# A change to a kernel

A Trainium2 kernel in Tile for eight cores. Each change is traced through the code before it is run; then its result is given, and at the end why.

## The inputs

From the reference program:

~~~python
kernel_name = 'mk_seq_preln_d1_jaxref_r4_edf942'
_drawn_inputs = setup_float32
def setup_float32(seed: int=0):
    np.random.seed(seed)
    _w = jnp.asarray
    def _L0_attn_setup():
        import jax, jax.numpy as jnp
        import numpy as np
        import math
        B, S, D = (8, 512, 256)
        def _trunc_normal(key, shape, fan_in, fan_out):
            std = math.sqrt(2.0 / (fan_in + fan_out))
            return jax.random.truncated_normal(key, -3.0, 3.0, shape, jnp.float32) * std
        key = jax.random.key(0)
        kx, kq, kk, kv, ko = jax.random.split(key, 5)
        return {'in_features': jax.random.normal(kx, (B, S, D), jnp.float32), 'Wq': _trunc_normal(kq, (D, D), D, D), 'Wk': _trunc_normal(kk, (D, D), D, D), 'Wv': _trunc_normal(kv, (D, D), D, D), 'Wo': _trunc_normal(ko, (D, D), D, D)}
    _L0_attn_in = _L0_attn_setup()
    def _L0_ffn_setup():
        import jax, jax.numpy as jnp
        import numpy as np
        E = 8
        D = 256
        H = 512
        TOP_K = 2
        key = jax.random.key(0)
        k_x, k_g, k_w1, k_w2 = jax.random.split(key, 4)
        B, S = (4, 512)
        inp = {'input': jax.random.normal(k_x, (B, S, D), dtype=jnp.float32), 'Wg': jax.random.normal(k_g, (D, E), dtype=jnp.float32) * 0.02, 'W1': jax.random.normal(k_w1, (E, D, H), dtype=jnp.float32) * 0.02, 'b1': jnp.zeros((E, H), dtype=jnp.float32), 'W2': jax.random.normal(k_w2, (E, H, D), dtype=jnp.float32) * 0.02, 'b2': jnp.zeros((E, D), dtype=jnp.float32)}
        return inp
    _L0_ffn_in = _L0_ffn_setup()
    _d = {'L0_attn_in_features': _L0_attn_in['in_features'], 'L0_attn_Wq': _L0_attn_in['Wq'], 'L0_attn_Wk': _L0_attn_in['Wk'], 'L0_attn_Wv': _L0_attn_in['Wv'], 'L0_attn_Wo': _L0_attn_in['Wo'], 'L0_ffn_Wg': _L0_ffn_in['Wg'], 'L0_ffn_W1': _L0_ffn_in['W1'], 'L0_ffn_b1': _L0_ffn_in['b1'], 'L0_ffn_W2': _L0_ffn_in['W2'], 'L0_ffn_b2': _L0_ffn_in['b2']}
    _x0 = _d['L0_attn_in_features']
    _d['L0_attn_in_features'] = jax.random.normal(jax.random.fold_in(jax.random.key(0), 1), (1, 4096, 256), dtype=_x0.dtype)
    del _x0
    return _d
def setup_float32(seed=0):
    import zlib
    import numpy as np
    out = dict(_drawn_inputs(seed))
    spreads = {'L0_ffn_b1': (0.0, 0.365), 'L0_ffn_b2': (0.0, 0.1)}
    factors = {}
    for name, (base, spread) in spreads.items():
        noise = np.random.default_rng([zlib.crc32(name.encode()), seed]).standard_normal(out[name].shape)
        drawn = base * np.exp(spread * noise) if base else spread * noise
        out[name] = jnp.asarray(drawn.astype(out[name].dtype))
    for name, factor in factors.items():
        out[name] = (out[name] * factor).astype(out[name].dtype)
    return out
def setup_inputs():
    return {k: jnp.asarray(v).astype(jnp.bfloat16) for k, v in setup_float32(0).items()}
~~~

## The kernel

This version passes the check below.

~~~python
import contextlib
import ml_dtypes
import numpy as np
import concourse.bass as bass
import concourse.tile as tile
from concourse import bass_isa, mybir
BF = mybir.dt.bfloat16
F32 = mybir.dt.float32
I32 = mybir.dt.int32
U32 = mybir.dt.uint32
ACT = mybir.ActivationFunctionType
ALU = mybir.AluOpType
AX = mybir.AxisListType
EPS = 1e-5
SCALE = 1.0 / 16.0
CAP = 56
BOUND = 70.0
def input_shard_spec():
    return {}
def kernel(tc, ins, outs):
    nc = tc.nc
    x = ins["L0_attn_in_features"][0]
    out = outs[0][0]
    pid = nc.sync.partition_id()
    p = np.arange(128)[:, None]
    mask_np = np.stack([(8 * (p % 16) + p // 16 <= 8 * np.arange(16)[None, :] + c) for c in range(8)])
    mask_tab = nc.inline_tensor(mask_np.astype(ml_dtypes.bfloat16), name="mask_tab")
    cb_np = np.concatenate(
        [
            np.eye(128),
            (p < np.arange(128)[None, :]).astype(np.float64),
            np.broadcast_to(np.arange(1, CAP + 1)[None, :], (128, CAP)),
            np.broadcast_to(np.arange(8)[None, :], (128, 8)),
        ],
        axis=1,
    )
    cb_tab = nc.inline_tensor(cb_np.astype(ml_dtypes.bfloat16), name="cb_tab")
    st = contextlib.ExitStack()
    with st:
        const = st.enter_context(tc.sbuf_pool(name="const", bufs=1))
        work = st.enter_context(tc.sbuf_pool(name="work", bufs=3))
        ptp = st.enter_context(tc.sbuf_pool(name="ptp", bufs=4))
        ps_s = st.enter_context(tc.psum_pool(name="ps_s", bufs=3))
        ps_o = st.enter_context(tc.psum_pool(name="ps_o", bufs=1))
        ps_t = st.enter_context(tc.psum_pool(name="ps_t", bufs=3))
        xq = const.tile([128, 4, 256], BF, name="xq")
        xqv = x.rearrange("(j p c) d -> p j c d", p=128, c=8)
        for js in (slice(0, 1), slice(1, 4)):
            nc.sync.dma_start(out=xq[:, js].unsqueeze(2), in_=xqv[:, js, bass.ds(pid, 1), :])
        EN = mybir.EngineType
        order = tc.manual_schedule(engines={EN.PE, EN.Pool})
        order.__enter__()
        start = tc.manual_schedule(engines={EN.PE, EN.Pool, EN.DVE, EN.Activation})
        start.__enter__()
        epst = const.tile([128, 1], F32, name="epst")
        nc.vector.memset(epst[:], EPS)
        dummy = const.tile([128, 1], F32, name="dummy")
        nc.scalar.activation(dummy[:], epst[:], ACT.Sqrt)
        cb = const.tile([128, 128 + 128 + CAP + 8], BF, name="cb")
        nc.scalar.dma_start(out=cb[:], in_=cb_tab[:, :])
        wts = {n: const.tile([128, 2, 256], BF, name=n) for n in ("Wq", "Wk", "Wv", "Wo")}
        def load_w(eng, n):
            eng.dma_start(out=wts[n][:], in_=ins["L0_attn_" + n].rearrange("(t p) d -> p t d", p=128))
        load_w(nc.scalar, "Wq")
        load_w(nc.scalar, "Wk")
        mask = const.tile([128, 16], BF, name="mask")
        nc.sync.dma_start(out=mask[:], in_=mask_tab[bass.ds(pid, 1), :, :].rearrange("o p i -> (o p) i"))
        ident = cb[:, 0:128]
        upper = cb[:, 128:256]
        iota_c = cb[:, 256:256 + CAP]
        iota8 = cb[:, 256 + CAP:264 + CAP]
        wg = const.tile([128, 2, 8], BF, name="wg")
        nc.sync.dma_start(out=wg[:], in_=ins["L0_ffn_Wg"].rearrange("(t p) e -> p t e", p=128))
        b1r = const.tile([32, 128], BF, name="b1r")
        nc.sync.dma_start(out=b1r[:], in_=ins["L0_ffn_b1"].rearrange("e (t p) -> (e t) p", p=128))
        load_w(nc.sync, "Wv")
        load_w(nc.sync, "Wo")
        w1 = const.tile([128, 8, 2, 512], BF, name="w1")
        w2 = const.tile([128, 8, 4, 256], BF, name="w2")
        w1v = ins["L0_ffn_W1"].rearrange("e (t p) h -> p e t h", p=128)
        w2v = ins["L0_ffn_W2"].rearrange("e (t p) d -> p e t d", p=128)
        xnq = [const.tile([128, 256], BF, name="xnq%d" % j) for j in range(4)]
        xnqT = [const.tile([128, 16, 2, 8], BF, name="xnqT%d" % j) for j in range(4)]
        vn = [const.tile([128, 8, 256], BF, name="vn%d" % j) for j in range(4)]
        xnT = [const.tile([128, 8, 256], BF, name="xnT%d" % j) for j in range(4)]
        qT = [const.tile([128, 2, 256], BF, name="qT%d" % h) for h in range(2)]
        res = [const.tile([128, 256], BF, name="res%d" % j) for j in range(4)]
        late = [const.tile([128, 8, 256], BF, name="late%d" % j) for j in range(4)]
        flags = const.tile([1, 8, 8], F32, name="flags")
        every = [const.tile([128, 8, 256], BF, name="every%d" % j) for j in range(4)]
        cc = st.enter_context(tc.collective(replica_groups=[list(range(8))], shared_outs=[v[:] for v in vn + xnT + every + late + [flags]], sems=17))
        mhalf = const.tile([128, 4], F32, name="mhalf")
        nc.gpsimd.memset(mhalf[:], -0.5)
        def rsqrt(y, v, n):
            ve = work.tile([128, n], F32, name="nv%d" % n)
            nc.vector.tensor_scalar(out=ve[:], in0=v, scalar1=EPS, scalar2=None, op0=ALU.add)
            nc.gpsimd.tensor_tensor(out=y, in0=ve[:], in1=mhalf[:, 0:n], op=ALU.pow)
        def ln(dst, src, js):
            n = len(js)
            stats = work.tile([128, n, 6], F32, name="stats%d" % n)
            mv = work.tile([128, n, 2], F32, name="mv%d" % n)
            rstd = work.tile([128, n], F32, name="rstd%d" % n)
            for i, j in enumerate(js):
                nc.vector.bn_stats(out=stats[:, i, :], in_=src(j))
                nc.vector.bn_aggr(out=mv[:, i, :], in_=stats[:, i, :])
            rsqrt(rstd[:], mv[:, :, 1], n)
            for i, j in enumerate(js):
                nc.vector.tensor_scalar(out=dst(j), in0=src(j), scalar1=mv[:, i, 0:1], scalar2=rstd[:, i:i + 1], op0=ALU.subtract, op1=ALU.mult)
        warm = const.tile([128, 512], BF, name="warm")
        nc.vector.memset(warm[:], 0.0)
        pw = ps_s.tile([128, 512], F32, name="pw", tag="s")
        def warm_up(n):
            for _ in range(n):
                nc.tensor.matmul(pw[:], lhsT=warm[:, 0:128], rhs=warm[:], start=True, stop=True)
        warm_up(6)
        stats = const.tile([128, 4, 6], F32, name="statsq")
        mv = const.tile([128, 4, 2], F32, name="mvq")
        std = const.tile([128, 4], F32, name="stdq")
        rstd = const.tile([128, 4], F32, name="rstdq")
        M = const.tile([128, 2, 256], BF, name="M")
        def stat(j):
            nc.vector.bn_stats(out=stats[:, j, :], in_=xq[:, j, :])
        def aggr(j):
            nc.vector.bn_aggr(out=mv[:, j, :], in_=stats[:, j, :])
        def root(js):
            nc.scalar.activation(std[:, js], mv[:, js, 1], ACT.Sqrt, bias=epst[:])
        def norm(j):
            nc.vector.tensor_scalar(out=xnq[j][:], in0=xq[:, j, :], scalar1=mv[:, j, 0:1], scalar2=rstd[:, j:j + 1], op0=ALU.subtract, op1=ALU.mult)
        def turn(j):
            pt = ps_t.tile([128, 2, 128], BF, name="ptq", tag="t")
            for a in range(2):
                nc.tensor.transpose(pt[:, a, :], xnq[j][:, 128 * a:128 * a + 128], ident)
            nc.vector.tensor_copy(xnqT[j][:].rearrange("p b k a -> p k a b"), pt[:].rearrange("p k (a b) -> p k a b", b=16))
            nc.vector.memset(xnq[j][:, 255:256], 1.0)
        def send_keys(j):
            inc = cc.remote_dma_broadcast_einops(xnT[j][:], xnqT[j][:].rearrange("p b k a -> p (b k a)"), remote_sem=cc.sems[j], repeat="R p f -> S p R f")
            cc.wait_inc(cc.sems[j], inc, acquire=[xnT[j][:]])
            inc = cc.remote_dma_broadcast_einops(
                vn[j][:], xnq[j][:], remote_sem=cc.sems[4 + j], repeat="R (a b) d -> S (R b) a d", sizes=dict(a=8, b=16)
            )
            cc.wait_inc(cc.sems[4 + j], inc, acquire=[vn[j][:]])
        def query(j):
            pt = ps_t.tile([128, 2, 128], F32, name="ptq2", tag="t")
            for a in range(2):
                for k in range(2):
                    nc.tensor.matmul(pt[:, a, :], lhsT=M[:, k, 128 * a:128 * a + 128], rhs=xnqT[j][:, :, k, :].rearrange("p b a -> p a b"), start=(k == 0), stop=(k == 1))
            nc.scalar.copy(qT[j // 2][:, :, 128 * (j % 2):128 * (j % 2) + 128], pt[:])
        pm_ = ps_t.tile([128, 2, 256], F32, name="pm_", tag="t")
        for a in range(2):
            for k in range(2):
                nc.tensor.matmul(pm_[:, a, :], lhsT=wts["Wq"][:, k, 128 * a:128 * a + 128], rhs=wts["Wk"][:, k, :], start=(k == 0), stop=(k == 1))
        warm_up(3)
        stat(0)
        aggr(0)
        root(slice(0, 1))
        stat(1)
        aggr(1)
        root(slice(1, 2))
        nc.scalar.copy(M[:], pm_[:])
        nc.scalar.activation(dummy[:], epst[:], ACT.Exp)
        for j in (0, 1):
            nc.vector.reciprocal(rstd[:, j:j + 1], std[:, j:j + 1])
            norm(j)
        for j in (0, 1):
            turn(j)
            send_keys(j)
        query(0)
        query(1)
        stat(2)
        stat(3)
        aggr(2)
        aggr(3)
        nc.vector.tensor_scalar(out=std[:, 2:4], in0=mv[:, 2:4, 1], scalar1=EPS, scalar2=None, op0=ALU.add)
        nc.gpsimd.tensor_tensor(out=rstd[:, 2:4], in0=std[:, 2:4], in1=mhalf[:, 2:4], op=ALU.pow)
        warm_up(5)
        norm(2)
        norm(3)
        wvl = const.tile([128, 2, 1], F32, name="wvl")
        wvd = const.tile([128, 2, 256], BF, name="wvd")
        Wov = const.tile([128, 2, 257], BF, name="Wov")
        WoT = const.tile([128, 2, 256], BF, name="WoT")
        b1t = const.tile([128, 32], F32, name="b1t")
        nb1 = const.tile([128, 32], F32, name="nb1")
        def make_wov0():
            ptw = ps_t.tile([128, 2, 256], BF, name="ptw", tag="t")
            for a in range(2):
                for b in range(2):
                    nc.tensor.transpose(ptw[:, a, 128 * b:128 * b + 128], wts["Wo"][:, b, 128 * a:128 * a + 128], ident)
            nc.vector.tensor_copy(WoT[:], ptw[:])
        def make_wov1():
            pt = ps_t.tile([128, 2, 256], F32, name="ptv", tag="t")
            for a in range(2):
                for k in range(2):
                    nc.tensor.matmul(pt[:, a, :], lhsT=wvd[:, k, 128 * a:128 * a + 128], rhs=WoT[:, k, :], start=(k == 0), stop=(k == 1))
            nc.vector.tensor_copy(Wov[:, :, 0:256], pt[:])
            nc.gpsimd.memset(Wov[:, 0, 256:257], 0.0)
            nc.gpsimd.tensor_copy(Wov[:, 1, 256:257], ident[:, 127:128])
            ptb = ps_t.tile([128, 32], BF, name="ptb", tag="t")
            nc.tensor.transpose(ptb[:], b1r[:], ident[:32, :32])
            nc.vector.tensor_copy(b1t[:], ptb[:])
            nc.gpsimd.tensor_scalar(out=nb1[:], in0=b1t[:], scalar1=-1.0, scalar2=None, op0=ALU.mult)
        ones = const.tile([128, 128], BF, name="ones")
        nc.gpsimd.memset(ones[:], 1.0)
        over = const.tile([128, 36], BF, name="over")
        flag = const.tile([1, 8], F32, name="flag")
        flagf = const.tile([1, 8], F32, name="flagf")
        flagi = const.tile([1, 1], I32, name="flagi")
        def check_queries(h):
            qsq = work.tile([128, 2, 256], BF, name="qsq")
            nc.gpsimd.tensor_tensor(out=qsq[:], in0=qT[h][:], in1=qT[h][:], op=ALU.mult)
            yield
            pn = ps_t.tile([128, 2], F32, name="pn", tag="t")
            for t in range(2):
                for k in range(2):
                    nc.tensor.matmul(pn[:, t:t + 1], lhsT=qsq[:, k, 128 * t:128 * t + 128], rhs=ones[:, 0:1], start=(k == 0), stop=(k == 1))
            nc.vector.tensor_scalar(out=over[:, 2 * h:2 * h + 2], in0=pn[:], scalar1=BOUND * BOUND, scalar2=None, op0=ALU.is_gt)
            yield
        def send_flags():
            pf = ps_t.tile([128, 36], F32, name="pf", tag="t")
            nc.tensor.matmul(pf[:], lhsT=ones[:], rhs=over[:], start=True, stop=True)
            nc.vector.reduce_max(flag[:, 0:1], pf[0:1, :], axis=AX.X)
            nc.gpsimd.tensor_copy(flag[:, 1:8], flag[:, 0:1].to_broadcast([1, 7]))
            inc = cc.remote_dma_broadcast_einops(flags[:], flag[:], remote_sem=cc.sems[12], repeat="R p f -> S p R f")
            cc.wait_inc(cc.sems[12], inc, acquire=[flags[:]])
        def read_flags():
            nc.gpsimd.tensor_tensor(out=flagf[:, 0:4], in0=flags[:, 0:4, 0], in1=flags[:, 4:8, 0], op=ALU.add)
            nc.gpsimd.tensor_tensor(out=flagf[:, 4:6], in0=flagf[:, 0:2], in1=flagf[:, 2:4], op=ALU.add)
            nc.gpsimd.tensor_tensor(out=flagf[:, 6:7], in0=flagf[:, 4:5], in1=flagf[:, 5:6], op=ALU.add)
            nc.gpsimd.tensor_scalar(out=flagi[:], in0=flagf[:, 6:7], scalar1=0.0, scalar2=None, op0=ALU.is_gt)
        OT = [const.tile([128, 2, 256], BF, name="OT%d" % h) for h in range(2)]
        o = {}
        marks = {}
        def qk(h, g):
            c0 = max(0, 16 * (g - 16 * h))
            diag = g >= 16 * h
            if g == 0:
                o[h] = [ps_o.tile([128, 256], F32, name="oacc%d" % d, tag="o%d" % d) for d in range(2)]
            s = ps_s.tile([128, 2, 256], F32, name="s")
            for gi in range(2):
                a, b = divmod(g + gi, 8)
                for k in range(2):
                    mm = nc.tensor.matmul(s[:, gi, c0:], lhsT=xnT[a][:].rearrange("p r (b f) -> p (r b) f", f=16)[:, :, 8 * k + b], rhs=qT[h][:, k, c0:], start=(k == 0), stop=(k == 1))
                    marks.setdefault((h, g), mm)
            pT = ptp.tile([128, 2, 256], BF, name="pT")
            nc.scalar.activation(pT[:, :, c0:], s[:, :, c0:], ACT.Exp, scale=SCALE)
            if diag:
                for gi in range(2):
                    cs = c0 + 16 * gi
                    with tc.high_priority() if h == 1 else contextlib.nullcontext():
                        nc.vector.tensor_mul(pT[:, gi, cs:cs + 16], pT[:, gi, cs:cs + 16], mask[:])
            return pT
        def pv(h, g, pT):
            c0 = max(0, 16 * (g - 16 * h))
            diag = g >= 16 * h
            last = 14
            for gi in range(2):
                cs = c0 + (16 * gi if diag else 0)
                for d in range(2):
                    nc.tensor.matmul(o[h][d][:, cs:], lhsT=vn[(g + gi) // 8][:, (g + gi) % 8, 128 * d:128 * d + 128], rhs=pT[:, gi, cs:], start=(g + gi == 0), stop=(g == last and gi == 1))
            if g == last:
                nc.vector.tensor_copy(OT[h][:, 0, :], o[h][0][:])
                nc.scalar.copy(OT[h][:, 1, :], o[h][1][:])
        x2 = [const.tile([128, 2, 256], F32, name="x2_%d" % h) for h in range(2)]
        xn2 = [const.tile([128, 2, 256], BF, name="xn2_%d" % h) for h in range(2)]
        G = [const.tile([128, 2, 8, CAP], BF, name="G%d" % h) for h in range(2)]
        ST = [const.tile([128, 2, 4, 128], BF, name="ST%d" % h) for h in range(2)]
        Y = const.tile([128, 4, 2, 256], BF, name="Y")
        htb = [const.tile([128, 4, 2, 64], BF, name="ht%d" % i) for i in range(8)]
        Gsb = [const.tile([128, 4, 2, 64], BF, name="Gs%d" % i) for i in range(4)]
        xg = [const.tile([128, 2, 4, 4, CAP], BF, name="xg%d" % h) for h in range(2)]
        def route_stages(h):
            v = {}
            def project(t):
                pt = ps_t.tile([128, 257], F32, name="pj", tag="t")
                for k in range(2):
                    nc.tensor.matmul(pt[:], lhsT=OT[h][:, k, 128 * t:128 * t + 128], rhs=Wov[:, k, :], start=(k == 0), stop=(k == 1))
                rs = work.tile([128, 1], F32, name="rs")
                nc.vector.reciprocal(rs[:], pt[:, 256:257])
                nc.vector.scalar_tensor_tensor(out=x2[h][:, t, :], in0=pt[:, 0:256], scalar=rs[:], in1=xq[:, 2 * h + t, :], op0=ALU.mult, op1=ALU.add)
                if t == 1:
                    ln(lambda j: xn2[h][:, j, :], lambda j: x2[h][:, j, :], [0, 1])
            def transposes():
                pt = ps_t.tile([128, 2, 2, 128], BF, name="ptx", tag="t")
                for t in range(2):
                    for k in range(2):
                        nc.tensor.transpose(pt[:, k, t, :], xn2[h][:, t, 128 * k:128 * k + 128], ident)
                v["xT"] = work.tile([128, 2, 2, 128], BF, name="xT")
                nc.vector.tensor_copy(v["xT"][:], pt[:])
            def logits():
                pl = ps_t.tile([128, 2, 8], F32, name="pl", tag="t")
                for t in range(2):
                    for k in range(2):
                        nc.tensor.matmul(pl[:, t, :], lhsT=v["xT"][:, k, t, :], rhs=wg[:, k, :], start=(k == 0), stop=(k == 1))
                lg = pl
                m8 = work.tile([128, 2, 8], F32, name="m8")
                i8 = work.tile([128, 2, 8], U32, name="i8")
                for t in range(2):
                    nc.vector.max(out=m8[:, t, :], in_=lg[:, t, :])
                    nc.vector.max_index(out=i8[:, t, :], in_max=m8[:, t, :], in_values=lg[:, t, :])
                oh = work.tile([128, 2, 2, 8], F32, name="oh")
                for t in range(2):
                    nc.vector.tensor_tensor(out=oh[:, t], in0=iota8.unsqueeze(1).to_broadcast([128, 2, 8]), in1=i8[:, t, 0:2].unsqueeze(2).to_broadcast([128, 2, 8]), op=ALU.is_equal)
                mk = work.tile([128, 2, 8], BF, name="mk")
                nc.vector.tensor_add(mk[:], oh[:, :, 0, :], oh[:, :, 1, :])
                v.update(m8=m8, oh=oh, mk=mk)
            def slots():
                pp = ps_t.tile([128, 2, 8], F32, name="pp", tag="t")
                nc.tensor.matmul(pp[:], lhsT=upper, rhs=v["mk"][:], start=True, stop=True)
                pm = work.tile([128, 2, 8], BF, name="pm")
                nc.vector.scalar_tensor_tensor(out=pm[:], in0=pp[:], scalar=1.0, in1=v["mk"][:], op0=ALU.add, op1=ALU.mult)
                nc.gpsimd.tensor_scalar(out=over[:, 4 + 16 * h:20 + 16 * h], in0=pm[:].rearrange("p t e -> p (t e)"), scalar1=float(CAP), scalar2=None, op0=ALU.is_gt)
                m8, oh = v["m8"], v["oh"]
                dl = work.tile([128, 2], F32, name="dl")
                nc.vector.tensor_sub(dl[:], m8[:, :, 1], m8[:, :, 0])
                z = work.tile([128, 2], F32, name="z")
                nc.scalar.activation(z[:], dl[:], ACT.Exp)
                s1 = work.tile([128, 2], F32, name="s1")
                s2 = work.tile([128, 2], F32, name="s2")
                nc.vector.tensor_scalar(out=s1[:], in0=z[:], scalar1=1.0, scalar2=None, op0=ALU.add)
                nc.vector.reciprocal(s1[:], s1[:])
                nc.vector.tensor_mul(s2[:], s1[:], z[:])
                v.update(s1=s1, s2=s2)
                for t in range(2):
                    nc.vector.tensor_tensor(out=G[h][:, t], in0=iota_c.unsqueeze(1).to_broadcast([128, 8, CAP]), in1=pm[:, t].unsqueeze(2).to_broadcast([128, 8, CAP]), op=ALU.is_equal)
            def scores():
                oh = v["oh"]
                scb = work.tile([128, 2, 8], BF, name="scb")
                sa = work.tile([128, 2, 8], F32, name="sa")
                sb = work.tile([128, 2, 8], F32, name="sb")
                nc.gpsimd.tensor_tensor(out=sa[:], in0=oh[:, :, 0, :], in1=v["s1"][:].unsqueeze(2).to_broadcast([128, 2, 8]), op=ALU.mult)
                nc.gpsimd.tensor_tensor(out=sb[:], in0=oh[:, :, 1, :], in1=v["s2"][:].unsqueeze(2).to_broadcast([128, 2, 8]), op=ALU.mult)
                nc.gpsimd.tensor_tensor(out=scb[:], in0=sa[:], in1=sb[:], op=ALU.add)
                v["scb"] = scb
                v["Gs"] = []
                for t in range(2):
                    Gs = Gsb[2 * h + t]
                    Gv = G[h][:, t].rearrange("p (k u) c -> p k u c", u=2)
                    sv = scb[:, t].rearrange("p (k u) -> p k u", u=2)
                    for u in range(2):
                        nc.gpsimd.tensor_tensor(out=Gs[:, :, u ^ t, 0:CAP], in0=Gv[:, :, u, :], in1=sv[:, :, u:u + 1].to_broadcast([128, 4, CAP]), op=ALU.mult)
                        nc.gpsimd.tensor_copy(Gs[:, :, u ^ t, CAP:CAP + 2], sv[:, :, u:u + 1].to_broadcast([128, 4, 2]))
                    v["Gs"].append(Gs)
            def gather(t):
                for k in range(2):
                    pg = ps_s.tile([128, 4, 2, CAP], F32, name="pg", tag="s")
                    nc.tensor.matmul(pg[:], lhsT=xn2[h][:, t, 128 * k:128 * k + 128], rhs=G[h][:, t], start=True, stop=True)
                    dst = xg[h][:, k, :, 0:4:3, :] if t == 0 else xg[h][:, k, :, 1:3, :]
                    nc.scalar.copy(dst, pg[:])
            def scatter(t):
                ptS = ps_t.tile([128, 4, 128], BF, name="ptS", tag="t")
                for k in range(4):
                    nc.tensor.transpose(ptS[:, k, :], v["Gs"][t][:, k].rearrange("p u c -> p (u c)"), ident)
                nc.scalar.copy(ST[h][:, t], ptS[:])
            def urgent(f, *args):
                with tc.high_priority():
                    f(*args)
            return v, [
                lambda: urgent(project, 0), lambda: urgent(project, 1), lambda: urgent(transposes), lambda: urgent(logits), lambda: urgent(slots), scores,
                lambda: gather(0), lambda: gather(1), lambda: scatter(0), lambda: scatter(1),
            ]
        po, hts = {}, {}
        for z in htb + Gsb:
            nc.gpsimd.memset(z[:], 0.0)
        nc.gpsimd.memset(Y[:], 0.0)
        b2v = ins["L0_ffn_b2"].rearrange("(o k t) d -> o k t d", o=1, t=2)
        for t in range(2):
            nc.sync.dma_start(out=Y[64 * t + CAP + 1:64 * t + CAP + 2, :, 0, :], in_=b2v[:, :, t, :])
            nc.sync.dma_start(out=Y[64 * t + CAP + 1:64 * t + CAP + 2, :, 1, :], in_=b2v[:, :, 1 - t, :])
        def up(i):
            h, e = divmod(i, 8)
            k, u = divmod(e, 2)
            ht = htb[e]
            ph = ps_s.tile([128, 4, 2, CAP], F32, name="ph", tag="s")
            for m in range(4):
                for d in range(2):
                    nc.tensor.matmul(ph[:, m], lhsT=w1[:, e, d, 128 * m:128 * m + 128], rhs=xg[h][:, d, k, 2 * u:2 * u + 2, :], start=(d == 0), stop=(d == 1))
            nc.vector.tensor_tensor(out=ht[:, :, :, 0:CAP], in0=ph[:], in1=nb1[:, 4 * e:4 * e + 4].unsqueeze(2).unsqueeze(3).to_broadcast([128, 4, 2, CAP]), op=ALU.max)
            hts[i] = ht
        def b1_slots():
            for e in range(8):
                nc.gpsimd.tensor_copy(htb[e][:, :, :, CAP:CAP + 1], b1t[:, 4 * e:4 * e + 4].unsqueeze(2).unsqueeze(3).to_broadcast([128, 4, 2, 1]))
        def down(i):
            h, e = divmod(i, 8)
            k, u = divmod(e, 2)
            py = ps_t.tile([128, 256], F32, name="py", tag="t")
            for m in range(4):
                nc.tensor.matmul(py[:], lhsT=hts[i][:, m].rearrange("p t c -> p (t c)"), rhs=w2[:, e, m, :], start=(m == 0), stop=(m == 3))
            nc.scalar.copy(Y[0:CAP + 1, k, u, :], py[0:CAP + 1, :])
            nc.scalar.copy(Y[64:65 + CAP, k, 1 - u, :], py[64:65 + CAP, :])
        def combine(h, k):
            if k == 0:
                po[h] = [ps_o.tile([128, 256], F32, name="po%d" % t, tag="o%d" % t) for t in range(2)]
            for t in range(2):
                nc.tensor.matmul(po[h][t][:], lhsT=ST[h][:, t, k, :], rhs=Y[:, k, t, :], start=(k == 0), stop=(k == 3))
            if k == 3:
                for t in range(2):
                    j = 2 * h + t
                    nc.vector.tensor_add(res[j][:], po[h][t][:], x2[h][:, t, :])
                    inc = cc.remote_dma_broadcast_einops(every[j][:], res[j][:], remote_sem=cc.sems[8 + j], repeat="R p d -> S p R d")
                    cc.wait_inc(cc.sems[8 + j], inc, acquire=[every[j][:]])
                    nc.sync.dma_start(out=ov[j], in_=every[j][:])
        ov = out.rearrange("(j p c) d -> j p c d", p=128, c=8)
        pairs = [(0, g) for g in range(0, 16, 2)] + [(1, g) for g in (0, 2, 4, 16, 6, 18, 8, 20, 10, 22, 24, 12, 26, 28, 30, 14)]
        rA = route_stages(0)[1]
        rB = route_stages(1)[1]
        chk = [check_queries(h) for h in range(2)]
        hooks = {
            1: [lambda: query(2), lambda: query(3)], 3: [make_wov0], 5: [make_wov1], 6: [lambda: next(chk[0])], 7: [lambda: next(chk[1]), b1_slots], 11: [lambda: next(chk[0]), lambda: next(chk[1])],
            9: rA[0:2], 13: rA[2:3], 14: rA[3:4], 16: rA[4:6], 18: rA[6:7], 20: rA[7:8],
        }
        LOOK = 3
        pts = {i: qk(*pairs[i]) for i in range(LOOK)}
        for j in (2, 3):
            turn(j)
            send_keys(j)
        nc.vector.tensor_copy(wvl[:], wts["Wv"][:, :, 255:256])
        for k in range(2):
            nc.vector.tensor_scalar(out=wvd[:, k, :], in0=wts["Wv"][:, k, :], scalar1=wvl[:, k, :], scalar2=None, op0=ALU.subtract)
        for i in range(len(pairs)):
            if i + LOOK < len(pairs):
                pts[i + LOOK] = qk(*pairs[i + LOOK])
            pv(*pairs[i], pts.pop(i))
            for f in hooks.get(i, []):
                f()
            if i == 1:
                start.__exit__(None, None, None)
        for e in range(8):
            for dd in (nc.sync.dma_start(out=w1[:, e], in_=w1v[:, e]), nc.sync.dma_start(out=w2[:, e], in_=w2v[:, e])):
                tc.add_manual_dep(dd.ins, marks[(1, 6)].ins.name, mybir.DependencyInfo(mybir.DependencyClass.Sync, mybir.DependencyReason.DATA), reason="weights after the exchange")
        steps = [
            [(up, 0)], rB[0:2], [(up, 1)], rA[8:9], [(down, 0)], [(up, 2)], rA[9:10], [(down, 1)], [(up, 3)], [(down, 2)], [(combine, 0, 0)],
            [(up, 4)], rB[2:3], [(down, 3)], [(up, 5)], rB[3:4], [(down, 4)], [(combine, 0, 1)], [(up, 6)], [(down, 5)], rB[4:6], [(up, 7)], [(down, 6)], [(combine, 0, 2)], rB[6:8],
            [(down, 7)], [(up, 8)], [(combine, 0, 3)], [(up, 9)], rB[8:9], [(down, 8)], rB[9:10],
            [(up, 10)], [(down, 9)], [send_flags], [(up, 11)], [(down, 10)], [(combine, 1, 0)], [(up, 12)], [(down, 11)], [(up, 13)], [(down, 12)], [(combine, 1, 1)], [read_flags],
            [(up, 14)], [(down, 13)], [(up, 15)], [(down, 14)], [(combine, 1, 2)], [(down, 15)], [(combine, 1, 3)],
        ]
        for f in sum(steps, []):
            if isinstance(f, tuple):
                f[0](*f[1:])
            else:
                f()
        order.__exit__(None, None, None)
        def safe_half(h, sl, sl1):
            mneg = sl1.tile([128, 16], F32, name="mneg")
            nc.vector.tensor_scalar(out=mneg[:], in0=mask[:], scalar1=1.0, scalar2=1e30, op0=ALU.subtract, op1=ALU.mult)
            mx = sl1.tile([128, 256], F32, name="mx")
            mall = sl1.tile([128, 256], F32, name="mall")
            oo = [ps_o.tile([128, 256], F32, name="so%d" % d, tag="o%d" % d) for d in range(2)]
            def masked(g):
                c0 = max(0, 16 * (g - 16 * h))
                a, b = divmod(g, 8)
                s = ps_s.tile([128, 256], F32, name="sx", tag="s")
                for k in range(2):
                    nc.tensor.matmul(s[:, c0:], lhsT=xnT[a][:].rearrange("p r (b f) -> p (r b) f", f=16)[:, :, 8 * k + b], rhs=qT[h][:, k, c0:], start=(k == 0), stop=(k == 1))
                sd = sl.tile([128, 256], F32, name="sd")
                nc.vector.tensor_copy(sd[:, c0:], s[:, c0:])
                if g >= 16 * h:
                    nc.vector.tensor_add(sd[:, c0:c0 + 16], sd[:, c0:c0 + 16], mneg[:])
                return c0, sd
            last = 16 * h + 15
            for g in range(last + 1):
                c0, sd = masked(g)
                if g == 0:
                    nc.vector.tensor_copy(mx[:], sd[:])
                else:
                    nc.vector.tensor_max(mx[:, c0:], mx[:, c0:], sd[:, c0:])
            nc.gpsimd.partition_all_reduce(mall[:], mx[:], 128, bass_isa.ReduceOp.max)
            for g in range(last + 1):
                c0, sd = masked(g)
                nc.vector.tensor_sub(sd[:, c0:], sd[:, c0:], mall[:, c0:])
                pT = sl.tile([128, 256], BF, name="pTx")
                nc.scalar.activation(pT[:, c0:], sd[:, c0:], ACT.Exp, scale=SCALE)
                for d in range(2):
                    nc.tensor.matmul(oo[d][:, c0:], lhsT=vn[g // 8][:, g % 8, 128 * d:128 * d + 128], rhs=pT[:, c0:], start=(g == 0), stop=(g == last))
            for d in range(2):
                nc.vector.tensor_copy(OT[h][:, d, :], oo[d][:])
            v, r = route_stages(h)
            for f in r[0:6]:
                f()
            pts = ps_t.tile([8, 2, 128], BF, name="ptsx", tag="t")
            for t in range(2):
                nc.tensor.transpose(pts[:, t, :], v["scb"][:, t, :], ident)
            b2 = sl1.tile([8, 256], BF, name="b2")
            nc.sync.dma_start(out=b2[:], in_=ins["L0_ffn_b2"][:, :])
            scT = sl1.tile([8, 2, 128], BF, name="scT")
            nc.vector.tensor_copy(scT[:], pts[:])
            scf = sl1.tile([128, 2, 8], F32, name="scf")
            nc.vector.tensor_copy(scf[:], v["scb"][:])
            for t in range(2):
                pb = ps_t.tile([128, 256], F32, name="pb", tag="t")
                nc.tensor.matmul(pb[:], lhsT=scT[:, t, :], rhs=b2[:], start=True, stop=True)
                nc.vector.tensor_add(x2[h][:, t, :], x2[h][:, t, :], pb[:])
            for e in range(8):
                ht = sl.tile([128, 4, 256], BF, name="htx")
                for m in range(4):
                    ph = ps_s.tile([128, 256], F32, name="phx", tag="s")
                    for d in range(2):
                        nc.tensor.matmul(ph[:], lhsT=w1[:, e, d, 128 * m:128 * m + 128], rhs=v["xT"][:, d].rearrange("p t q -> p (t q)"), start=(d == 0), stop=(d == 1))
                    nc.scalar.activation(ht[:, m, :], ph[:], ACT.Relu, bias=b1t[:, 4 * e + m:4 * e + m + 1])
                for t in range(2):
                    py = ps_t.tile([128, 256], F32, name="pyx", tag="t")
                    for m in range(4):
                        nc.tensor.matmul(py[:], lhsT=ht[:, m, 128 * t:128 * t + 128], rhs=w2[:, e, m, :], start=(m == 0), stop=(m == 3))
                    nc.vector.scalar_tensor_tensor(out=x2[h][:, t, :], in0=py[:], scalar=scf[:, t, e:e + 1], in1=x2[h][:, t, :], op0=ALU.mult, op1=ALU.add)
            for t in range(2):
                j = 2 * h + t
                rx = sl1.tile([128, 256], BF, name="rx%d" % t)
                nc.vector.tensor_copy(rx[:], x2[h][:, t, :])
                inc = cc.remote_dma_broadcast_einops(late[j][:], rx[:], remote_sem=cc.sems[13 + j], repeat="R p d -> S p R d")
                cc.wait_inc(cc.sems[13 + j], inc, acquire=[late[j][:]])
                nc.sync.dma_start(out=ov[j], in_=late[j][:])
        unsafe = nc.values_load(flagi[:], min_val=0, max_val=1)
        with tc.If(unsafe == 1):
            with tc.sbuf_pool(name="sl", bufs=3) as sl, tc.sbuf_pool(name="sl1", bufs=1) as sl1:
                for h in range(2):
                    safe_half(h, sl, sl1)
~~~

## The check

Each version is built for the chip and then run in the instruction-level simulator with its race detector on. The run must end, and the outputs must be finite and agree with the reference within bounds. A version can fail by a data race, a semaphore race, a deadlock, NaN or inf, wrong values, a read of memory that it has not written, or a refusal by the build. The simulator fills memory that was never written with NaN and refuses most reads of bytes that still belong to an earlier tile. Tile gives a tile its slot at its first write; tiles of one tag take their slots in the order in which the code first writes them, while other ready work may be reordered; a deadlock over slots is found when the kernel is built.

## Change 1, to the kernel above

~~~diff
--- before.py
+++ after.py
@@ -54,8 +54,7 @@
         start.__enter__()
         epst = const.tile([128, 1], F32, name="epst")
         nc.vector.memset(epst[:], EPS)
-        dummy = const.tile([128, 1], F32, name="dummy")
-        nc.scalar.activation(dummy[:], epst[:], ACT.Sqrt)
+        nc.scalar.preload_act_table_set("natural_log_exp_and_others")
         cb = const.tile([128, 128 + 128 + CAP + 8], BF, name="cb")
         nc.scalar.dma_start(out=cb[:], in_=cb_tab[:, :])
         wts = {n: const.tile([128, 2, 256], BF, name=n) for n in ("Wq", "Wk", "Wv", "Wo")}
@@ -89,12 +88,10 @@
         flags = const.tile([1, 8, 8], F32, name="flags")
         every = [const.tile([128, 8, 256], BF, name="every%d" % j) for j in range(4)]
         cc = st.enter_context(tc.collective(replica_groups=[list(range(8))], shared_outs=[v[:] for v in vn + xnT + every + late + [flags]], sems=17))
-        mhalf = const.tile([128, 4], F32, name="mhalf")
-        nc.gpsimd.memset(mhalf[:], -0.5)
         def rsqrt(y, v, n):
             ve = work.tile([128, n], F32, name="nv%d" % n)
-            nc.vector.tensor_scalar(out=ve[:], in0=v, scalar1=EPS, scalar2=None, op0=ALU.add)
-            nc.gpsimd.tensor_tensor(out=y, in0=ve[:], in1=mhalf[:, 0:n], op=ALU.pow)
+            nc.scalar.activation(ve[:], v, ACT.Ln, bias=epst[:])
+            nc.scalar.activation(y, ve[:], ACT.Exp, scale=-0.5)
         def ln(dst, src, js):
             n = len(js)
             stats = work.tile([128, n, 6], F32, name="stats%d" % n)
@@ -123,7 +120,8 @@
         def aggr(j):
             nc.vector.bn_aggr(out=mv[:, j, :], in_=stats[:, j, :])
         def root(js):
-            nc.scalar.activation(std[:, js], mv[:, js, 1], ACT.Sqrt, bias=epst[:])
+            nc.scalar.activation(std[:, js], mv[:, js, 1], ACT.Ln, bias=epst[:])
+            nc.scalar.activation(rstd[:, js], std[:, js], ACT.Exp, scale=-0.5)
         def norm(j):
             nc.vector.tensor_scalar(out=xnq[j][:], in0=xq[:, j, :], scalar1=mv[:, j, 0:1], scalar2=rstd[:, j:j + 1], op0=ALU.subtract, op1=ALU.mult)
         def turn(j):
@@ -157,9 +155,7 @@
         aggr(1)
         root(slice(1, 2))
         nc.scalar.copy(M[:], pm_[:])
-        nc.scalar.activation(dummy[:], epst[:], ACT.Exp)
         for j in (0, 1):
-            nc.vector.reciprocal(rstd[:, j:j + 1], std[:, j:j + 1])
             norm(j)
         for j in (0, 1):
             turn(j)
@@ -170,8 +166,7 @@
         stat(3)
         aggr(2)
         aggr(3)
-        nc.vector.tensor_scalar(out=std[:, 2:4], in0=mv[:, 2:4, 1], scalar1=EPS, scalar2=None, op0=ALU.add)
-        nc.gpsimd.tensor_tensor(out=rstd[:, 2:4], in0=std[:, 2:4], in1=mhalf[:, 2:4], op=ALU.pow)
+        root(slice(2, 4))
         warm_up(5)
         norm(2)
         norm(3)
@@ -296,10 +291,12 @@
                 i8 = work.tile([128, 2, 8], U32, name="i8")
                 for t in range(2):
                     nc.vector.max(out=m8[:, t, :], in_=lg[:, t, :])
+                for t in range(2):
                     nc.vector.max_index(out=i8[:, t, :], in_max=m8[:, t, :], in_values=lg[:, t, :])
                 oh = work.tile([128, 2, 2, 8], F32, name="oh")
-                for t in range(2):
-                    nc.vector.tensor_tensor(out=oh[:, t], in0=iota8.unsqueeze(1).to_broadcast([128, 2, 8]), in1=i8[:, t, 0:2].unsqueeze(2).to_broadcast([128, 2, 8]), op=ALU.is_equal)
+                nc.vector.tensor_tensor(
+                    out=oh[:], in0=iota8.unsqueeze(1).unsqueeze(1).to_broadcast([128, 2, 2, 8]), in1=i8[:, :, 0:2].unsqueeze(3).to_broadcast([128, 2, 2, 8]), op=ALU.is_equal
+                )
                 mk = work.tile([128, 2, 8], BF, name="mk")
                 nc.vector.tensor_add(mk[:], oh[:, :, 0, :], oh[:, :, 1, :])
                 v.update(m8=m8, oh=oh, mk=mk)
@@ -345,7 +342,7 @@
                     pg = ps_s.tile([128, 4, 2, CAP], F32, name="pg", tag="s")
                     nc.tensor.matmul(pg[:], lhsT=xn2[h][:, t, 128 * k:128 * k + 128], rhs=G[h][:, t], start=True, stop=True)
                     dst = xg[h][:, k, :, 0:4:3, :] if t == 0 else xg[h][:, k, :, 1:3, :]
-                    nc.scalar.copy(dst, pg[:])
+                    (nc.vector.tensor_copy if k == 0 and (t or not h) else nc.scalar.copy)(dst, pg[:])
             def scatter(t):
                 ptS = ps_t.tile([128, 4, 128], BF, name="ptS", tag="t")
                 for k in range(4):
@@ -403,10 +400,14 @@
         pairs = [(0, g) for g in range(0, 16, 2)] + [(1, g) for g in (0, 2, 4, 16, 6, 18, 8, 20, 10, 22, 24, 12, 26, 28, 30, 14)]
         rA = route_stages(0)[1]
         rB = route_stages(1)[1]
+        def load_experts():
+            for e in range(8):
+                for dd in (nc.sync.dma_start(out=w1[:, e], in_=w1v[:, e]), nc.sync.dma_start(out=w2[:, e], in_=w2v[:, e])):
+                    tc.add_manual_dep(dd.ins, marks[(1, 6)].ins.name, mybir.DependencyInfo(mybir.DependencyClass.Sync, mybir.DependencyReason.DATA), reason="weights after the exchange")
         chk = [check_queries(h) for h in range(2)]
         hooks = {
             1: [lambda: query(2), lambda: query(3)], 3: [make_wov0], 5: [make_wov1], 6: [lambda: next(chk[0])], 7: [lambda: next(chk[1]), b1_slots], 11: [lambda: next(chk[0]), lambda: next(chk[1])],
-            9: rA[0:2], 13: rA[2:3], 14: rA[3:4], 16: rA[4:6], 18: rA[6:7], 20: rA[7:8],
+            8: rA[0:2], 12: rA[2:3], 13: rA[3:4], 15: rA[4:6], 16: [load_experts], 17: rA[6:7], 18: rA[7:8], 19: rA[8:9], 20: rA[9:10], 21: [lambda: up(0)], 22: [lambda: up(1)],
         }
         LOOK = 3
         pts = {i: qk(*pairs[i]) for i in range(LOOK)}
@@ -424,11 +425,8 @@
                 f()
             if i == 1:
                 start.__exit__(None, None, None)
-        for e in range(8):
-            for dd in (nc.sync.dma_start(out=w1[:, e], in_=w1v[:, e]), nc.sync.dma_start(out=w2[:, e], in_=w2v[:, e])):
-                tc.add_manual_dep(dd.ins, marks[(1, 6)].ins.name, mybir.DependencyInfo(mybir.DependencyClass.Sync, mybir.DependencyReason.DATA), reason="weights after the exchange")
         steps = [
-            [(up, 0)], rB[0:2], [(up, 1)], rA[8:9], [(down, 0)], [(up, 2)], rA[9:10], [(down, 1)], [(up, 3)], [(down, 2)], [(combine, 0, 0)],
+            [(down, 0)], rB[0:2], [(up, 2)], [(down, 1)], [(up, 3)], [(down, 2)], [(combine, 0, 0)],
             [(up, 4)], rB[2:3], [(down, 3)], [(up, 5)], rB[3:4], [(down, 4)], [(combine, 0, 1)], [(up, 6)], [(down, 5)], rB[4:6], [(up, 7)], [(down, 6)], [(combine, 0, 2)], rB[6:8],
             [(down, 7)], [(up, 8)], [(combine, 0, 3)], [(up, 9)], rB[8:9], [(down, 8)], rB[9:10],
             [(up, 10)], [(down, 9)], [send_flags], [(up, 11)], [(down, 10)], [(combine, 1, 0)], [(up, 12)], [(down, 11)], [(up, 13)], [(down, 12)], [(combine, 1, 1)], [read_flags],
~~~

### Trace

**1. The hunks, in order.**
- The `dummy` tile and its Sqrt go; `nc.scalar.preload_act_table_set("natural_log_exp_and_others")` comes in on ScalarE.
- `mhalf` goes; `rsqrt` becomes Ln and Exp on ScalarE through `ve` (tag `nv2`).
- `root` becomes Ln into `std`, then Exp into `rstd`.
- The `dummy` Exp and two reciprocals go.
- The add and `pow` for blocks 2 and 3 become `root(slice(2, 4))`.
- `logits`: both `max` come before both `max_index`; one four-dimensional `is_equal` fills `oh`.
- `gather`: some copies of `pg` (tag `s`) move to VectorE.
- `load_experts` wraps the `w1`/`w2` loads and runs at hook 16.
- The `rA` hooks move earlier; both scatters, `up(0)` and `up(1)` enter hooks 19 to 22.
- `steps` loses those four entries.

**2. Removed names.** Does anything still read `dummy` or `mhalf`? `dummy` had two uses, both deleted. `mhalf` was read in `rsqrt` and in the block 2/3 `pow`, both replaced. `epst`, now read by `rsqrt` too, is a const tile filled by `nc.vector.memset(epst[:], EPS)` before any use. No dangling name remains.

**3. The arithmetic.** Is `rstd` still right? `Ln(1.0 * var + EPS)` followed by `Exp(-0.5 * that)` gives (var + EPS)^-0.5, what Sqrt and reciprocal gave. The argument is positive, so Ln yields no NaN. The Trainium skill's ScalarE page puts exp and ln in one set, the one preloaded, and measures exp at no more than 165 ULP over [1, 2), about 2e-5 relative. The results feed bf16 tiles, whose rounding is far coarser. Copy appears in every set, so `nc.scalar.copy` needs no other table. Whether the builder accepts the preload call under that name cannot be read from the printed lines; it carries no tile operand.

**4. Order at the start.** Four engines are held to code order until `i == 1`. Is there a cycle?
- ScalarE: DMAs, Ln/Exp for block 0, Ln/Exp for block 1, copy of `M`, copies of `query(0)` and `query(1)`, Ln/Exp for 2:4, then the exps of `qk`.
- VectorE: stat 0, aggr 0, stat 1, aggr 1, norm 0, norm 1, turn copies 0 and 1, stat 2, 3, aggr 2, 3, norm 2, norm 3.

Norm 0 needs Exp 0, which needs aggr 0, earlier on VectorE. The query copies need PE, which needs turn copies 0 and 1 and `M`; those need only the first `root` calls and `pm_`. Root 2:4 needs aggr 3, placed after the turns. Norm 2 then waits on ScalarE. Every edge points backward in code order, so the graph is acyclic. Each operand is written under its own name before its read: `std[:, js]` by Ln, `rstd[:, js]` by Exp. Ln to Exp on one engine is a read after write that Tile tracks and gives a semaphore.

**5. The wide `is_equal`.** `iota8` is [128, 8]; two `unsqueeze(1)` make [128, 1, 1, 8], broadcast to [128, 2, 2, 8]. `i8[:, :, 0:2]` is [128, 2, 2], then [128, 2, 2, 1], broadcast likewise. `oh` is [128, 2, 2, 8]. Element (t, s, e) compares e with `i8[:, t, s]`, as before. Are the patterns too deep? Each has a partition dim and three free dims: in1 steps 8, 1, 0. The Trainium skill's scalar-operand page gives tensor_tensor three 3-D patterns, and its SBUF page counts channels apart from the step pairs, so three free dims fit. Both inputs start at partition 0, so no quadrant mismatch arises.

**6. Reordered max.** `m8[:, t]` is full before `max_index` t reads it, and `pl` stays live through the second loop. Each `max_index` still names its own `m8` row, so nothing is crossed.

**7. `gather` on VectorE.** For h = 0, k = 0 goes to VectorE for both t; for h = 1 only t = 1 does. The source is one PSUM tensor in fp32, the target bf16 SBUF: legal for VectorE. The target has three free dims (4, 2, 56). The k = 0 and k = 1 regions are disjoint; slices 0:4:3 and 1:3 together cover all four positions. `up` reads only after all four copies, through tracked dependencies.

**8. Earlier `rA`.** Pair 7 is (0, 14), whose `pv` writes `OT[0]`. Hook 8 runs after `pv` of pair 8, so `project` reads a written `OT[0]`. `Wov` comes at hook 5. Transposes at 12, logits 13, slots and scores 15, gathers 17 and 18, scatters 19 and 20: the order of the list is kept, and `v["Gs"]` exists by 19. `Gsb` and `htb` are zeroed before the loop; `b1_slots` runs at 7.

**9. Experts.** Does `marks[(1, 6)]` exist at hook 16? In `pairs`, indices 8 to 12 are (1,0), (1,2), (1,4), (1,16), (1,6). Index 12 is issued at i = 9, since LOOK = 3. So the key exists, and the matmul precedes the DMAs. `up(0)` at 21 follows the write of `w1[:, 0]` in code, so Tile makes it wait; `down(0)` reads `w2` later still. PE stalls at `up(0)` on a DMA whose manual dependency is an older PE matmul, with no loop.

**10. Slots of tag `s`, three buffers.** At i = 17 PE issues qk 20, pv 17, then two `pg`. Before them the slots hold pairs 18, 19, 20. The first `pg` takes 18's slot, freed by exp 18, which needs a `pT` buffer: four buffers, so that of pair 14, already consumed by `pv` 14. The second needs exp 19 and pair 15, also passed. Then qk 21 takes 20's slot; exp 20 needs pair 16's `pT`, passed. At i = 18 qk 21 precedes pv 18, correcting the placing just given: qk 21 still comes after both `pg`, so the conclusion stands.

At i = 21 there is no qk (24 is out of range). `ph` for `up(0)` waits for an older exp; exp 23 needs `pT` of 19, consumed at i = 19. `up(1)` at 22 likewise. pv 22 and 23 need no slot of `s`. No hold-and-wait appears.

**11. Tag `t` and reuse of `htb`.** Tag `t` tiles are all first written by PE in code order and drained by one or two consumers. `htb[0]` is rewritten by `up(8)`, which follows `down(0)` in `steps`. `ST[0]` is written by both scatters before `combine(0, 0)`. `steps` runs each of up 0 to 15 exactly once with the hooks: 0 and 1 in hooks, 2 onward listed; every `down(i)` follows its `up(i)`.

**12. Fallback path.** `safe_half` uses `r[0:6]`, whose indices are unmoved, and `rsqrt` works there with `epst`.

**13. Weighing.** No fault was found. The riskiest new access is the read of `w1` by `up(0)` inside the loop, closed by `16: [load_experts]` preceding `21: [lambda: up(0)]`. The residual doubts are the preload call and the scheduler's treatment of the moved work. The forecast is a pass.

Verdict before the run: it passes the check (chance of passing: 85 in 100).

### Result

The version passed the check.

## Why change 1 passed

A near version read memory that it had not written, or went out of bounds:

~~~text
concourse.bass_interp.WorkerFailure: Worker process crashed during simulation: 1 (exit code 1), 2 (exit code 1), 3 (exit code 1), 4 (exit code 1), 5 (exit code 1), 6 (exit code 1), 8 (exit code 1)
Worker 1 raised RuntimeError: Attempt to read data for sbuf tensor w1_140 (id: 16) accessed memory that's uninitialized
(The other workers' errors are in this exception's `raised`, and on stderr.)
~~~

From that version to this one:

~~~diff
--- before.py
+++ after.py
@@ -401,8 +401,12 @@
         rA = route_stages(0)[1]
         rB = route_stages(1)[1]
+        def load_experts():
+            for e in range(8):
+                for dd in (nc.sync.dma_start(out=w1[:, e], in_=w1v[:, e]), nc.sync.dma_start(out=w2[:, e], in_=w2v[:, e])):
+                    tc.add_manual_dep(dd.ins, marks[(1, 6)].ins.name, mybir.DependencyInfo(mybir.DependencyClass.Sync, mybir.DependencyReason.DATA), reason="weights after the exchange")
         chk = [check_queries(h) for h in range(2)]
         hooks = {
             1: [lambda: query(2), lambda: query(3)], 3: [make_wov0], 5: [make_wov1], 6: [lambda: next(chk[0])], 7: [lambda: next(chk[1]), b1_slots], 11: [lambda: next(chk[0]), lambda: next(chk[1])],
-            8: rA[0:2], 12: rA[2:3], 13: rA[3:4], 15: rA[4:6], 17: rA[6:7], 18: rA[7:8], 19: rA[8:9], 20: rA[9:10], 21: [lambda: up(0)], 22: [lambda: up(1)],
+            8: rA[0:2], 12: rA[2:3], 13: rA[3:4], 15: rA[4:6], 16: [load_experts], 17: rA[6:7], 18: rA[7:8], 19: rA[8:9], 20: rA[9:10], 21: [lambda: up(0)], 22: [lambda: up(1)],
         }
         LOOK = 3
@@ -422,7 +426,4 @@
             if i == 1:
                 start.__exit__(None, None, None)
-        for e in range(8):
-            for dd in (nc.sync.dma_start(out=w1[:, e], in_=w1v[:, e]), nc.sync.dma_start(out=w2[:, e], in_=w2v[:, e])):
-                tc.add_manual_dep(dd.ins, marks[(1, 6)].ins.name, mybir.DependencyInfo(mybir.DependencyClass.Sync, mybir.DependencyReason.DATA), reason="weights after the exchange")
         steps = [
             [(down, 0)], rB[0:2], [(up, 2)], [(down, 1)], [(up, 3)], [(down, 2)], [(combine, 0, 0)],
~~~

The riskiest place is `up(0)`, moved from `steps` to hook 21 inside the pair loop: its matmuls read `w1[:, e, d, ...]`. Tile derives a dependency from accesses already traced, so the `w1` DMA must be traced before its reader. `16: [load_experts]` does that, and `21: [lambda: up(0)]` then waits for the data. `marks[(1, 6)]` is already set: (1, 6) is index 12 of `pairs`, issued at i = 9.

The near version keeps hooks 21 and 22 but leaves the load loop after the pair loop. There `up(0)` has no earlier write of `w1` to wait for. Its run ended with "Attempt to read data for sbuf tensor w1_140 ... accessed memory that's uninitialized". The message names no instruction, but in that version only `up(0)` and `up(1)` are traced as readers of `w1` ahead of the load loop, so the reader is a matmul of one of them. The two versions differ only in where the loads are traced.

In the kernel before the change, the load loop stood after the pair loop and `(up, 0)` opened `steps`, so the write also came first. The deciding rule, tracing order, comes from the code and from Tile's tracking of earlier accesses; the message confirms the unwritten read. `w2` needed no such move: its first reader, `down(0)`, stays in `steps`. A chip run of either version: not run.

The trace in hindsight. Step 9 decided it: hook 16 traces the `w1` DMAs before hook 21 reads them, and the near run fails on exactly that tensor.

Step 10 is false in "`ph` for `up(0)` waits for an older exp": the tag `s` sequence is 18, 19, 20, pg, pg, 21, pg, pg, 22, 23, ph, so three tiles back stands the second `pg` of `gather(1)`, emptied by a ScalarE copy. `up(1)` is the one behind exp 22.

Step 11 is false in "drained by one or two consumers": `pl` has four, two `max` and two `max_index`.

The pass settles the doubts about the preload call being accepted and about the moved work's schedule, in the build and simulator only.

To carry over. When a reader moves earlier in a Tile kernel, as `up(0)` did into the pair loop, check that the DMA filling its operand is traced before it, since a load traced later gives that read nothing to wait for.
